# A change to a kernel

A Trainium2 kernel in raw Bass. Each change is traced through the code before it is run; then its result is given, and at the end why.

## The inputs

From the reference program:

~~~python
kernel_name = 'mk_conv_seq_d2_conv_nhwc256_r4_d6868b'
~~~

The reference program's inputs, by name, type and shape:

~~~text
x: float32 [1, 64, 64, 64]
L0_conv_sin_i: float32 [1, 64, 16]
L0_conv_cos_i: float32 [1, 64, 16]
L0_conv_sin_j: float32 [1, 64, 16]
L0_conv_cos_j: float32 [1, 64, 16]
L0_conv_gia: float32 [64]
L0_conv_bia: float32 [64]
L0_conv_gib: float32 [64]
L0_conv_bib: float32 [64]
L0_conv_Wq_i: float32 [64, 64]
L0_conv_Wkv_i: float32 [64, 128]
L0_conv_Wo_i: float32 [64, 64]
L0_conv_bo_i: float32 [64]
L0_conv_gja: float32 [64]
L0_conv_bja: float32 [64]
L0_conv_gjb: float32 [64]
L0_conv_bjb: float32 [64]
L0_conv_Wq_j: float32 [64, 64]
L0_conv_Wkv_j: float32 [64, 128]
L0_conv_Wo_j: float32 [64, 64]
L0_conv_bo_j: float32 [64]
L1_conv_ln1_w: float32 [64]
L1_conv_ln1_b: float32 [64]
L1_conv_in_proj_w: float32 [328, 64]
L1_conv_conv_w: float32 [192, 4]
L1_conv_conv_b: float32 [192]
L1_conv_dt_bias: float32 [8]
L1_conv_A_log: float32 [8]
L1_conv_D_param: float32 [8]
L1_conv_ssm_norm_w: float32 [128]
L1_conv_out_proj_w: float32 [64, 128]
L1_conv_ff_g: float32 [64]
L1_conv_ff_v: float32 [64, 64]
L1_conv_ff_b: float32 [64]
L1_conv_ln2_w: float32 [64]
L1_conv_ln2_b: float32 [64]
L1_conv_fc1_g: float32 [64]
L1_conv_fc1_v: float32 [64, 64]
L1_conv_fc1_b: float32 [64]
L1_conv_fc2_g: float32 [64]
L1_conv_fc2_v: float32 [64, 64]
L1_conv_fc2_b: float32 [64]
~~~

## The kernel

This version passes the check below. Parts that the changes do not touch are left out, as marked.

~~~python
from contextlib import ExitStack
import numpy as np
import concourse.bass as bass
from concourse import mybir
F32 = mybir.dt.float32
ALU = mybir.AluOpType
ACT = mybir.ActivationFunctionType
AX = mybir.AxisListType.X
P = 128
GRID = 64
DIM = 64
HEADS, HD = 4, 16
SSM_H, SSM_P, STATE = 8, 16, 32
INNER = SSM_H * SSM_P
LN_EPS = 1e-5
TILES = GRID // 2
CT = 8
CHUNKS = TILES // CT
# ... lines 19 to 25 stand in the diff
              cos_i=CW, sin_i=CW, w_xbc=INNER + 2 * STATE, tap_a=INNER + 2 * STATE, tap_b=INNER + 2 * STATE,
              w_dt=SSM_H, w_z=2 * P, w_out=2 * P, norm_w=2 * P, ff_vt=DIM, fc1_vt=P, fc2_vt=P,
              ff_v=DIM, fc1_v=DIM, fc2_v=DIM, conv_bx=INNER, dt_bias=SSM_H, a_log=SSM_H, d_par=SSM_H)
COLS = dict(ga_j=1, ba_j=1, gb_j=1, bb_j=1, ga_i=1, ba_i=1, gb_i=1, bb_i=1, bo_j=1, bo_i=1, ln1_w=1,
            ln1_b=1, ln2_w=1, ln2_b=1, ff_g=1, ff_b=1, fc1_g=1, fc1_b=1, fc2_g=1, fc2_b=1, conv_bbc=1)
def offsets(widths):
    at, out = 0, {}
    for name, w in widths.items():
# ... lines 34 to 50 stand in the diff
        elif n == 3:
            a, b, c = [], [("k", 3)], [("bo", 0)]
# ... lines 53 to 59 stand in the diff
        c += [("ut", q) for q in range(CHUNKS) if UT_STEP[q] == n]
        c += [("xt", q) for q in range(CHUNKS) if XT_STEP[q] == n]
        c += [("xp", k) for k, at in enumerate(XP_STEP) if at == n]
        steps[n] = (a, b, c)
    return steps
GROUPS = ((0, 8), (8, 16), (16, 24), (24, 28), (28, 32))
SQUARE_STEP = (20, 22, 27, 31, 33)
PROJ_STEP = (22, 24, 29, 32, 34)
NORM_STEP = (25, 27, 32, 35, 37)
MLP_STEPS = ((28, 29, 30), (28, 30, 31), (36, 37, 38), (37, 38, 39), (38, 39, 40))
TAIL_STEP = 33
# ... lines 71 to 77 stand in the diff
    steps = {m: [] for m in range(SSM_STEPS)}
    for m in range(TILES // 2 - len(XP_STEP)):
        steps[m].append(("xp", len(XP_STEP) + m))
    for c in range(1, CHUNKS):
        steps[CT * (c - 1) + 2].append(("bc", c))
        steps[CT * (c - 1) + 4].append(("z0", c))
        steps[CT * (c - 1) + 5].append(("z1", c))
    for o in range(len(GROUPS)):
        steps[PROJ_STEP[o]] += [("ms", o), ("op", o)]
        steps[PROJ_STEP[o] + 1].append(("yo", o))
    for o in range(len(GROUPS)):
        for kind, at in zip(("f1", "f2", "fo"), MLP_STEPS[o]):
            steps[at].append((kind, o))
        steps[NORM_STEP[o]].append(("ht", o))
    return before, steps
def ring_plan(order, tail_at, scan_at):
    side, before, held, turn = [], [], [None, None, None], 0
    for r, use in enumerate(order[:tail_at + 2]):
        kind = use[0]
        if use in (("q", 0), ("k", 1)):
            banks = ()
        elif kind in ("k", "q", "v"):
            banks = (0, 1)
        elif kind in ("xr", "wo", "yt", "fold", "bo"):
# ... lines 102 to 106 left out
        before.append([u for u in dict.fromkeys(held[b] for b in banks) if u])
# ... lines 108 to 110 left out
def build(nc, x, consts, params, cols, out):
# ... lines 112 to 122 left out
    x_v = x.rearrange("o (u t i) j c -> t i j (o u) c", t=2, i=2)
    x_rows = x.rearrange("o i (h j) c -> h (o i) (j c)", h=2)
    out_v = out.rearrange("o (u t i) j c -> t i j (o u) c", t=2, i=2)
    turned = nc.dram_tensor("attention_j_turned", (GRID, GRID, DIM), F32, kind="Internal").ap()
    turned_w = turned.rearrange("i (m g a k) c -> a m g i k c", m=2, g=CHUNKS, a=2)
    turned_r = turned.rearrange("(u t i) j c -> t i j u c", t=2, i=2)
    with ExitStack() as ctx:
        def sb(name, shape, where=ctx):
            return where.enter_context(nc.sbuf_tensor(name, shape, F32))
        def sem(name):
            return ctx.enter_context(nc.semaphore(name))
        ring = ctx.enter_context(nc.psum_tensor("ring", [P, 3 * CW], F32))
        score = ctx.enter_context(nc.psum_tensor("score", [P, 2 * CW], F32))
        p_turn = ctx.enter_context(nc.psum_tensor("p_turn", [P, 2 * CW], F32))
        oz = ctx.enter_context(nc.psum_tensor("oz", [P, CW], F32))
        RING = [ring[:, CW * b:CW * b + CW] for b in range(3)]
        SCORE, PT = ([t[:, CW * b:CW * b + CW] for b in range(2)] for t in (score, p_turn))
# ... lines 140 to 148 left out
        def cst(name):
            return c_sb[:, co[name][0]:co[name][1]]
# ... lines 151 to 155 left out
        x_tok = sb("x_tok", [P, 16, 2 * DIM])
        back = sb("back", [P, 16, 2 * DIM])
# ... lines 158 to 165 left out
        y_t = sb("y_t", [P, 2, CHUNKS, CW])
# ... lines 167 to 188 left out
        q_rot = sb("q_rot", [P, 2, CW], att)
        k_bd = sb("k_bd", [P, 2, 2, CW], att)
        v_bd = sb("v_bd", [P, 2, CT * HEADS, 2 * HD], att)
# ... lines 192 to 195 left out
        z_log = sb("z_log", [P, 2, CW // 2], att)
        z_inv = sb("z_inv", [P, 2, CW // 2], att)
        o_t = sb("o_t", [P, 2, CW], att)
        wo_b = sb("wo_b", [P, CW], att)
        wo_e = sb("wo_e", [P, CW], att)
        rot_cos = sb("rot_cos", [P, 2, CW], att)
        rot_sin = sb("rot_sin", [P, 2, CW], att)
        rot_swap = sb("rot_swap", [P, 2, CW], att)
        k_rot = sb("k_rot", [P, CW], att)
        spare = sb("spare", [P, CW], att)
        y_tok = sb("y_tok", [P, CHUNKS, CW], att)
# ... lines 207 to 209 left out
        b_c = sb("b_c", [P, 2, CW], ssm)
        b_s = sb("b_s", [2 * STATE, 2, CW], ssm)
        c_s = sb("c_s", [2 * STATE, 2, CW], ssm)
        z_s = sb("z_s", [P, 2, 2, CT, GRID], ssm)
# ... lines 214 to 219 left out
        y_g = sb("y_g", [P, CHUNKS, 2, CT, GRID], ssm)
        u2 = sb("u2", [P, CHUNKS, CW], ssm)
# ... lines 222 to 225 left out
        dt_tmp = y_t[:, 0, 0:3, :].rearrange("p a n -> p (a n)")[:, 0:5 * TILES * SSM_H].rearrange("p (k n) -> p k n", k=5)
        xth = [ap.rearrange("p (t n) -> p t n", t=4) for ap in (y_t[:, 1, 0, :], y_t[:, 0, 3, :])]
        y_sq = y_t[:, 0, 0:2, :]
        y_n, y_o = y_t[:, 0, 2, :], y_t[:, 0, 3, :]
        flat_back = [back[:, 4 * k:4 * k + 4, :].rearrange("p u n -> p (u n)") for k in range(4)]
        h_t, f_1 = flat_back[0:2], flat_back[2:4]
        rms_r, z_th, f_2, rms_l = y_t[:, 1, 0, :], y_t[:, 1, 1:3, :], y_t[:, 1, 1:3, :], y_t[:, 1, 3, :]
# ... lines 233 to 236 left out
        turned_out = sem("turned_out")
        out_done = sem("out_done")
        eps_set = sem("eps_set")
        v_zeroed = sem("v_zeroed")
# ... lines 241 to 246 stand in the diff
        taps_ready = sem("taps_ready")
        out_scaled = sem("out_scaled")
        out_folded = sem("out_folded")
        w_out_ready = sem("w_out_ready")
# ... lines 251 to 262 left out
        ln_centred = sem("ln_centred")
# ... lines 264 to 273 left out
        k_added = sem("k_added")
        k_ready = sem("k_ready")
# ... lines 276 to 334 left out
        x_in = sem("x_in")
        back_in = [sem(f"back_in{q}") for q in range(CHUNKS)]
# ... lines 337 to 367 left out
        def x_of(layer, q):
            return x_tok[:, 4 * q:4 * q + 4, :].rearrange("p u n -> p (u n)")
        def groups(ap):
            return ap.rearrange("p (a c) -> p a c", c=DIM)
# ... lines 372 to 378 left out
        def middle(use):
            return pair_of(use)[:, CW // 2:3 * CW // 2]
        def half_of(use, r):
            return pair_of(use)[:, CW // 2 * (r + 1):CW // 2 * (r + 2)]
        def outer_half(use, r):
            return pair_of(use)[:, 3 * CW // 2 * r:3 * CW // 2 * r + CW // 2]
        def outer(use):
            return pair_of(use)[:, 0:2 * CW].rearrange("p (x n) -> p x n", x=4)[:, 0:4:3, :]
        def weight(ap, d, name):
            return ap[:, DIM * WEIGHTS[d][name]:DIM * WEIGHTS[d][name] + DIM]
        def bias_at(d, name):
            at = BIASES[d] + WEIGHTS[d][name]
            return b_att[:, at:at + 1]
# ... lines 392 to 401 left out
        def wide(ap, n=CT):
# ... lines 403 to 405 left out
        HALVES = [(tau, ip) for tau in range(2) for ip in range(2)]
        def part_of(tile, q, tau, ip):
            return tile[64 * tau:64 * tau + 64, 4 * q:4 * q + 4, DIM * ip:DIM * ip + DIM]
        def store(eng, o, tau):
            first, end = GROUPS[o]
            for ip in range(2):
                eng.dma_start(out_v[tau, ip, :, first // 2:end // 2],
                              x_tok[64 * tau:64 * tau + 64, first // 2:end // 2, DIM * ip:DIM * ip + DIM]).then_inc(out_done, 16)
        @block.sync
        def _(sp):
            first, late = po["wqkv_i"][0], po["cos_i"][0]
            for a in range(CHUNKS):
                sp.dma_start(x_rows_of(a)[0:64, :], x_rows[0, :, CW * a:CW * a + CW]).then_inc(xa_in[a], 16)
                if a == 0:
                    sp.dma_start(p_sb[:, :first], params[:, :first]).then_inc(params_in, 16)
                    sp.dma_start(l_sb[:, :], cols).then_inc(cols_in, 16)
            sp.dma_start(p_sb[:, first:late], params[:, first:late]).then_inc(mid_in, 16)
            sp.dma_start(p_sb[:, late:], params[:, late:]).then_inc(late_in, 16)
            def swap(g, slot):
                sp.wait_ge(rotated, 4 * g + 2 * slot + 2)
# ... lines 426 to 450 stand in the diff
                for dst, half, shift in ((ut_a, 1, 1), (ut_b, 0, 2), (ut_b, 1, 3)):
                    for m in range(2):
                        src = u2[64 * m:64 * m + 64, q, :].rearrange("p (t j) -> p t j", j=GRID)
                        sp.dma_start(dst[64 * half:64 * half + 64, CT * q:CT * q + CT, m, shift:GRID],
                                     src[:, :, 0:GRID - shift]).then_inc(ut_in[q], 16)
            for o in range(len(GROUPS)):
                sp.wait_ge(o_added, o + 1)
                store(sp, o, 0)
                if o < CHUNKS - 2:
                    store(sp, o, 1)
            sp.wait_ge(out_done, 64 * len(GROUPS))
        @block.tensor
        def _(pe):
            def mm(dst, lhsT, rhs, start=True, stop=True):
                return pe.matmul(dst, lhsT, rhs, start=start, stop=stop, skip_group_check=True)
            def turn(dst, src, n=4):
# ... lines 467 to 472 stand in the diff
                w = par("wqkv_" + "ji"[d])
                for name in WEIGHTS[d]:
                    at = BIASES[d] + WEIGHTS[d][name]
                    b = col(("ba_" if name in ("q", "qs") else "bb_") + "ji"[d])
                    for m in range(2 if name != "v" else 0):
                        rows = slice(64 * m, 64 * m + 64)
                        last = mm(oz[rows, at:at + 1], weight(w, d, name)[rows, :], b[rows, :])
                if d == 1:
                    for e in range(2):
                        at = BIASES[e] + WEIGHTS[e]["v"]
# ... lines 483 to 488 stand in the diff
                tail = 2 + len(DEC)
                if r >= tail_at + tail:
                    drained(pe, order[r - tail])
# ... lines 492 to 497 left out
            def att_use(use):
# ... lines 499 to 510 left out
                if kind in ("q", "k"):
                    for r in range(2):
                        for a in range(2):
                            last = mm(half_of(use, r)[64 * a:64 * a + 64, :], weight(w_att[d][64 * r:64 * r + 64, :], d, kind),
                                      xn_cols(d, c, r, a))
                    if g == 0:
                        for r in range(2):
                            for a in range(2):
                                last = mm(outer_half(use, r)[64 * a:64 * a + 64, :],
                                          weight(w_att[d][64 * r:64 * r + 64, :], d, kind + "s"), xn_cols(d, c, r, a))
                elif kind == "v" and d == 0:
                    for k in range(2):
                        for a in range(2):
                            for u in range(2):
                                last = mm(half_of(use, u)[:, DIM * (2 * k + a):DIM * (2 * k + a) + DIM],
                                          xn_cols(0, c, u, a)[:, P * k:P * k + P], weight(w_att[d][64 * u:64 * u + 64, :], d, "v"))
                elif kind == "v":
                    for u in range(2):
                        for k in range(2):
                            for a in range(2):
                                for m in range(2):
                                    for r in range(2):
                                        row = 64 * m + 32 * r
                                        last = mm(half_of(use, u)[row:row + 32, DIM * (2 * k + a):DIM * (2 * k + a) + DIM],
                                                  xn_i[64 * r:64 * r + 64, 16 * c + 8 * u + 4 * k + 2 * a + m, :],
                                                  weight(w_att[d][64 * r:64 * r + 64, :], d, "v"))
                elif kind == "xr":
                    pe.wait_ge(ln_done, g + 1)
                    last = turn(dst, xhat[:, g % 2, :])
                elif kind == "bo":
                    pe.wait_ge(mid_in, 16)
                    pe.wait_ge(bias_here, 2)
                    for d in range(2):
                        at = BIASES[d] + WEIGHTS[d]["v"]
                        last = mm(dst[:, d:d + 1], par("wo_" + "ji"[d]), b_att[:, at:at + 1])
                elif kind == "wo":
                    pe.wait_ge(o_ready, 2 * g + 2)
                    pe.wait_ge(mid_in, 16)
                    last = mm(dst[:, :], par("wo_j" if d == 0 else "wo_i"), o_t[:, g % 2, :])
# ... lines 550 to 560 left out
            def ssm_use(use):
                kind, c = use
                dst = take(use)
                if kind == "xt":
                    pe.wait_ge(y_ready, CHUNKS + c + 1)
                    last = turn(dst, y_t[:, 1, c, :])
# ... lines 567 to 569 left out
                elif kind == "bc":
                    pe.wait_ge(ut_in[c], 96)
                    pe.wait_ge(ut_here, 2 * c + 2)
                    for half, (w, u) in enumerate(((w_bca, ut_a), (w_bcb, ut_b))):
                        for part in range(2):
                            for m in range(2):
                                row = 64 * part + 32 * m
                                last = mm(dst[row:row + 32, :], w[:, STATE * part:STATE * part + STATE],
                                          u[:, CT * c:CT * c + CT, m, :], start=half == 0, stop=half == 1)
                elif kind in ("z0", "z1"):
                    hh = int(kind[1])
                    last = mm(dst[:, :], par("w_z")[:, P * hh:P * hh + P], u2[:, c, :])
                elif kind == "xp":
                    pe.wait_ge(ut_in[2 * c // CT], 96)
                    pe.wait_ge(ut_here, 2 * (2 * c // CT) + 2)
                    pe.wait_ge(taps_ready, 5)
                    for k in range(2):
                        t, w = 2 * c + k, INNER + SSM_H
                        mm(dst[:, w * k:w * k + INNER], ut_b[:, t, :, :].rearrange("p s j -> p (s j)"), w_xb[:, :],
                           start=True, stop=False)
                        last = mm(dst[:, w * k:w * k + w], ut_a[:, t, :, :].rearrange("p s j -> p (s j)"), w_xdt[:, :],
                                  start=False, stop=True)
                elif kind == "ms":
# ... lines 593 to 597 left out
                    for hh in range(1 if c < CHUNKS - 1 else 2):
                        last = mm(dst[:, 0:w.stop - w.start], cst("mean_bd"), y_sq[:, hh, w], start=hh == 0,
                                  stop=c < CHUNKS - 1 or hh == 1)
                elif kind == "op":
                    w = in_chunk(c)
                    pe.wait_ge(gated, GROUPS[c][1] // 4)
                    for hh in range(2):
                        last = mm(dst[:, 0:w.stop - w.start], w_ofd[:, hh, :, :].rearrange("p s c -> p (s c)"),
                                  y_g[:, GROUPS[c][0] // CT, hh, :, :].rearrange("p t j -> p (t j)")[:, w], start=hh == 0, stop=hh == 1)
# ... lines 607 to 612 left out
                elif kind == "f1":
                    w = in_chunk(c)
                    pe.wait_ge(h_ready, c + 1)
                    last = mm(dst[:, 0:w.stop - w.start], par("fc1_vt"), h_t[side(c)][:, w])
                elif kind == "f2":
                    w = in_chunk(c)
                    pe.wait_ge(f1_ready, c + 1)
                    last = mm(dst[:, 0:w.stop - w.start], par("fc2_vt"), f_1[side(c)][:, w])
                elif kind == "fo":
                    pe.wait_ge(f2_ready, c + 1)
                    last = turn(dst, f_2[:, side(c), in_chunk(c)], (GROUPS[c][1] - GROUPS[c][0]) // 2)
# ... lines 624 to 632 stand in the diff
                    g, u = divmod(n, 2)
                    if u == 0:
                        pe.wait_ge(q_ready, g + 1)
                        pe.wait_ge(k_ready, 2 * g + 2)
                    if n >= 1:
                        pe.wait_ge(s_centred, n)
                    for k in range(2):
                        for m in range(2):
                            at = CW // 2 * u + P * k + GRID * m
                            for a in range(2):
                                for hp in range(2):
                                    rows = slice(64 * a + 32 * hp, 64 * a + 32 * hp + 32)
                                    dst = SCORE[hp][64 * a:64 * a + 64, 256 * k:256 * k + 256]
                                    last = mm(dst.rearrange("p (r m j) -> p m r j", r=2, m=2)[:, m], q_rot[rows, g % 2, at:at + GRID],
                                              k_bd[rows, g % 2, :, at:at + GRID])
                    last.then_inc(scored, 1)
                for use in att_slots[n][0]:
                    att_use(use)
                if 1 <= n <= UNITS:
# ... lines 652 to 655 left out
                    for hp in range(2):
                        if e >= 1:
                            pe.wait_ge(p_copied, 2 * e + hp - 1)
                        turn(PT[hp], prob[:, e % 2, 4 * hp:4 * hp + 4, :].rearrange("p k n -> p (k n)")).then_inc(p_turned, 1)
                for use in att_slots[n][1]:
                    att_use(use)
                if 1 <= n <= UNITS:
# ... lines 663 to 669 left out
                    else:
                        pe.wait_ge(bias_here, 2)
                    pts = prob_t[:, e % 2, :, :].rearrange("p (hp k r) n -> p hp r k n", hp=2, k=2)
                    for k in range(2):
                        for a in range(2):
                            for h in range(HEADS):
                                mm(OUT[32 * h:32 * h + 32, P * k + GRID * a:P * k + GRID * a + GRID],
                                   v_bd[:, g % 2, 16 * u + 8 * k + 4 * a + h, :], pts[:, h // 2, h % 2, k, GRID * a:GRID * a + GRID])
                    for h in range(HEADS):
                        last = mm(OUT_Z[32 * h:32 * h + 32, :], cst("v_mask"), pts[:, h // 2, h % 2, :, :])
                    last.then_inc(av_done, 1)
                for use in att_slots[n][2]:
                    att_use(use)
            for use in ssm_before:
                ssm_use(use)
            for m in range(SSM_STEPS):
                if m < TILES:
# ... lines 687 to 689 left out
                    mm(DEC[m % LAPS][:, :], cst("later"), a_msk[:, m % LAPS, :, :].rearrange("p h t -> p (h t)"))\
                        .then_inc(decayed, 1)
                e = m - 2
                if 0 <= e < TILES:
# ... lines 694 to 701 left out
                    for hh in range(2):
                        at = P * (e % 4) + GRID * hh
# ... lines 704 to 711 left out
                if m < TILES and m % 4 == 0:
# ... lines 713 to 720 left out
                    for t in range(4):
                        at = GRID * ((m + t) % CT)
# ... lines 723 to 744 left out
        def ln_mean(v, m):
# ... lines 746 to 749 left out
            v.tensor_scalar(ln_n[:, m, 0:n], ln_s[:, m, 0:n], -1.0 / DIM, None, ALU.mult).then_inc(ln_negmean, 1)
        def ln_centre(v, m):
# ... lines 752 to 754 left out
            v.tensor_tensor(groups(cen[:, m % 2, 0:w]), groups(src), deep(ln_n[:, m, 0:n], DIM), ALU.add).then_inc(ln_centred, 1)
        def ln_scalar_a(a, m):
            n, w = ln_shape(m)
            a.wait_ge(ln_centred, m + 1)
# ... lines 759 to 761 left out
        def ln_vector_b(v, m):
            n, w = ln_shape(m)
            v.wait_ge(ln_squared, m + 1)
            v.tensor_reduce(ln_v[:, m, 0:n], groups(sqr[:, m % 2, 0:w]), AX, ALU.add).then_inc(ln_var, 1)
        def ln_scalar_b(a, m):
            n, w = ln_shape(m)
            a.wait_ge(ln_var, m + 1)
            a.activation(ln_l[:, m, 0:n], ln_v[:, m, 0:n], ACT.Ln, bias=eps_col[:, 0:1], scale=1.0 / DIM).then_inc(ln_log, 1)
            a.wait_ge(ln_log, m + 1)
            a.activation(ln_r[:, m, 0:n], ln_l[:, m, 0:n], ACT.Exp, scale=-0.5).then_inc(ln_rstd, 1)
        def ln_vector_c(v, m):
            n, w = ln_shape(m)
            v.wait_ge(ln_rstd, m + 1)
            if m >= 2:
                wait_ln_turned(v, m - 2)
            v.tensor_tensor(groups(xhat[:, m % 2, 0:w]), groups(cen[:, m % 2, 0:w]), deep(ln_r[:, m, 0:n], DIM), ALU.mult)\
                .then_inc(ln_done, 1)
        def k_sum(engine, g):
# ... lines 780 to 783 left out
            engine.tensor_tensor(in_order(d, k_rot[:, :]), as_made(d, rot_cos[:, 0, :]), as_made(d, rot_swap[:, 0, :]),
                                 ALU.add if g else ALU.subtract)\
                .then_inc(k_added, 1)
# ... lines 787 to 791 left out
            engine.tensor_tensor(in_order(d, q_rot[:, g % 2, :]), as_made(d, rot_cos[:, 1, :]), as_made(d, rot_swap[:, 1, :]),
                                 ALU.add if g else ALU.subtract)\
                .then_inc(q_ready, 1)
        def k_mask(engine, g, r):
# ... lines 796 to 801 stand in the diff
            v.wait_ge(xa_in[0], 32)
            ln_vector_a(v, 0)
            ln_vector_b(v, 0)
            ln_vector_c(v, 0)
            v.wait_ge(bias_made, 1)
# ... lines 807 to 813 stand in the diff
            v.wait_ge(params_in, 16)
            def late_weights():
                v.wait_ge(late_in, 16)
# ... lines 817 to 828 left out
            def late_scales():
# ... lines 830 to 835 left out
                v.tensor_tensor(d_ident[:, :, :], wide(cst("ident2"), SSM_H), deep(d_half[:, :], GRID), ALU.mult)\
# ... lines 837 to 870 left out
            def att_use(use):
                kind, g = use
                if kind in ("k", "q"):
                    slot = ("k", "q").index(kind)
                    filled(v, use)
                    d = g // CHUNKS
                    if g >= 1:
                        v.wait_ge((k_added, q_ready)[slot], g)
                    if g >= 2:
                        v.wait_ge((k_swapped, q_swapped)[slot], 32 * (g - 1))
                    if d == 1:
                        v.wait_ge(sin_signed, 2)
                        v.wait_ge(late_in, 16)
                    bias = bias_at(d, kind)
                    v.scalar_tensor_tensor(rot_cos[:, slot, :].rearrange("p (t j) -> p t j", j=GRID),
                                           middle(use).rearrange("p (t j) -> p t j", j=GRID), bias, table_of(d, par("cos_" + "ji"[d])),
                                           ALU.add, ALU.mult).then_inc(rotated, 1)
                    if g >= 1:
                        v.scalar_tensor_tensor(rot_sin[:, slot, :].rearrange("p (t j) -> p t j", j=GRID),
                                               middle(use).rearrange("p (t j) -> p t j", j=GRID), bias, table_of(d, sin_s[d][:, 0:(GRID, CW)[d]]),
                                               ALU.add, ALU.mult).then_inc(rotated, 1)
                    else:
                        v.scalar_tensor_tensor(rot_swap[:, slot, :].rearrange("p (r n) -> p r n", r=2), outer(use),
                                               bias_at(d, kind + "s"),
                                               wide(sin_s[0][:, :], 2),
                                               ALU.add, ALU.mult).then_inc(rotated, 1)
                elif kind == "bo":
                    src = filled(v, use)
                    for d in range(2):
                        v.tensor_tensor(bo_v[:, d:d + 1], src[:, d:d + 1], col("bo_" + "ji"[d]), ALU.add).then_inc(bo_ready, 1)
                elif kind == "xt":
                    src = filled(v, use)
                    v.wait_ge(x_halved, g + 1)
                    v.scalar_tensor_tensor(x_of(0, g), src[:, :], 0.5, flat_back[g], ALU.mult, ALU.add).then_inc(x1_ready, 1)
                    v.wait_ge(x1_ready, g + 1)
                    ln_vector_a(v, CHUNKS + g)
                elif kind == "xp":
                    xp_use(g)
                elif kind == "fold":
                    src = filled(v, use)
                    for hh in range(2):
                        for s in range(2):
                            last = v.tensor_scalar(w_ofd[:, hh, s, :], src[:, DIM * hh:DIM * hh + DIM],
                                                   cst("sp_mask")[:, s:s + 1], None, ALU.mult)
                    last.then_inc(w_out_ready, 1)
            for use in att_steps[-1]:
# ... lines 917 to 925 stand in the diff
                if n < UNITS:
                    v.wait_ge(scored, n + 1)
                    sc = score[:, :].rearrange("p (h j) -> p h j", j=GRID)
                    v.tensor_reduce(s_max[:, n % 2, :], sc, AX, ALU.max).then_inc(s_maxed, 1)
                e = n - 2
                if 0 <= e < UNITS:
                    g, u = divmod(e, 2)
                    v.wait_ge(z_inverted, e + 1)
                    if u == 0 and g >= 2:
                        filled(v, ("wo", g - 2))
                    v.tensor_tensor(o_t[:, g % 2, CW // 2 * u:CW // 2 * (u + 1)], OUT, z_inv[:, e % 2, :], ALU.mult).then_inc(o_ready, 1)
# ... lines 937 to 942 left out
                if n == 1:
                    ln_vector_c(v, 2)
                    v.wait_ge(xa_in[3], 32)
                    ln_vector_a(v, 3)
                for use in att_steps[n]:
                    if use[0] in ("k", "q"):
                        att_use(use)
                if n == 0:
                    v.wait_ge(xa_in[2], 32)
                    ln_vector_a(v, 2)
                    ln_vector_b(v, 2)
                if n == 2:
                    ln_vector_b(v, 3)
                    ln_vector_c(v, 3)
                g, odd = divmod(n, 2)
                c = g - 2
                if (0 <= c < ATT_CHUNKS - 1) if odd else c == ATT_CHUNKS - 1:
                    v.wait_ge(wo_biased, c + 1)
                    v.scalar_tensor_tensor(y_t[:, c // CHUNKS, c % CHUNKS, :], wo_e[:, :], 1.0, wo_b[:, :], ALU.min, ALU.add)\
                        .then_inc(y_ready, 1)
# ... lines 963 to 969 stand in the diff
                for q in range(CHUNKS):
                    if n == XT_STEP[q] + 1:
                        ln_vector_b(v, CHUNKS + q)
                    if n == UT_STEP[q] - 1:
                        ln_vector_c(v, CHUNKS + q)
                if n == XT_STEP[0] + 1:
                    filled(v, ("v", ATT_CHUNKS - 1))
                    v.wait_ge(turned_out, 64 * CHUNKS)
# ... lines 978 to 980 left out
                if n == DT_STEP:
                    softplus_a(0)
                if n == DT_STEP + 1:
                    softplus_b(0)
                if n == DT_STEP + 2:
# ... lines 986 to 1001 left out
            def x_silu(k):
                v.wait_ge(xth_ready, k + 1)
                at = xv[:, 4 * k:4 * k + 4, :].rearrange("p t n -> p (t n)")
                v.scalar_tensor_tensor(at, xth[k % 2].rearrange("p t n -> p (t n)"), 1.0, at, ALU.add, ALU.mult)\
# ... lines 1006 to 1011 left out
            for m in range(SSM_STEPS):
# ... lines 1013 to 1065 left out
                if m < TILES and m % 4 == 0:
# ... lines 1067 to 1070 left out
                    v.tensor_tensor(g_m[:, k % 2, :, :], GB[k % 2].rearrange("p (t j) -> p t j", j=GRID),
                                    wide(cst("tri_quarter"), 4), ALU.mult).then_inc(g_masked, 1)
# ... lines 1073 to 1077 left out
        def _(a):
            for q in range(CHUNKS):
                a.dma_start(x_rows_of(q)[64:128, :], x_rows[1, :, CW * q:CW * q + CW]).then_inc(xa_in[q], 16)
# ... lines 1081 to 1086 left out
            ln_scalar_b(a, 0)
            def late_weights():
# ... lines 1089 to 1093 left out
                a.activation(nrm_r[:, :], nrm_l[:, :], ACT.Exp, scale=-0.5).then_inc(nrm_rs, 1)
            def att_use(use):
                kind, g = use
                if kind == "v":
                    filled(a, use)
                    if g >= 2:
                        a.wait_ge(av_done, 2 * (g - 2) + 2)
                    else:
                        a.wait_ge(v_zeroed, 1)
                    for m in range(2):
                        rows = slice(64 * m, 64 * m + 64)
                        a.activation(v_bd[rows, g % 2, :, HD * m:HD * m + HD], middle(use)[rows, :].rearrange("p (t d) -> p t d", d=HD),
                                     ACT.Identity).then_inc(v_ready, 1)
                elif kind == "xr":
                    src = filled(a, use)
                    a.activation(xn_j[:, 4 * g:4 * g + 4, :, :].rearrange("p k h i -> p (k h i)"), src[:, :], ACT.Identity)\
                        .then_inc(xn_ready, 1)
                elif kind == "wo":
                    src = filled(a, use)
                    if g >= 1:
                        a.wait_ge(y_ready, g)
                    bias = bo_v[:, g // CHUNKS:g // CHUNKS + 1]
                    e, b = wo_e[:, :], wo_b[:, :]
                    a.wait_ge(bo_ready, 2)
                    if g >= CHUNKS:
                        src = src.rearrange("p (k r j) -> p k r j", k=CT, r=2)
                        e, b = (ap.rearrange("p (k j r) -> p k r j", k=CT, r=2) for ap in (e, b))
                    a.activation(e, src, ACT.Exp, bias=bias).then_inc(wo_exped, 1)
                    a.wait_ge(wo_exped, g + 1)
                    a.activation(b, src, ACT.Relu, bias=bias).then_inc(wo_biased, 1)
                elif kind == "ut":
                    src = filled(a, use)
                    a.wait_ge(turned_out, 64 * CHUNKS)
                    a.activation(u2[:, g, :], src[:, :], ACT.Identity, bias=col("ln1_b"), scale=col("ln1_w")).then_inc(u2_ready, 1)
                    a.wait_ge(u2_ready, g + 1)
                    for m in range(2):
                        a.activation(ut_a[0:64, CT * g:CT * g + CT, m, :],
                                     u2[64 * m:64 * m + 64, g, :].rearrange("p (t j) -> p t j", j=GRID), ACT.Identity)\
                            .then_inc(ut_here, 1)
                elif kind == "yt":
                    src = filled(a, use)
                    a.activation(y_tok[:, g, :], src[:, :], ACT.Identity).then_inc(y_turned, 1)
            def softplus_a(part):
# ... lines 1137 to 1139 left out
                a.activation(dt_fin[:, 0, cols_of], dt_tmp[:, 1, cols_of], ACT.Exp, scale=-1.0).then_inc(dt_act, 1)
            def softplus_b(part):
                cols_of = slice(SSM_H * DT_PARTS[part][0], SSM_H * DT_PARTS[part][1])
                a.wait_ge(dt_chain, 6 * part + 2)
# ... lines 1144 to 1162 stand in the diff
                    if e >= 2:
                        a.wait_ge(av_done, e - 1)
                    for hp in range(2):
                        a.wait_ge(p_turned, 2 * e + hp + 1)
                        a.activation(prob_t[:, e % 2, 4 * hp:4 * hp + 4, :].rearrange("p k n -> p (k n)"), PT[hp], ACT.Identity)\
# ... lines 1168 to 1173 stand in the diff
                        a.wait_ge(p_turned, 2 * n - 2)
                    a.activation(prob[:, n % 2, :, :].rearrange("p k n -> p (k n)"),
                                 s_cen[:, n % 2, :, :].rearrange("p h j -> p (h j)"), ACT.Exp).then_inc(exped, 1)
                if 0 <= e < UNITS:
# ... lines 1178 to 1182 left out
                    a.activation(z_inv[:, e % 2, :], z_log[:, e % 2, :], ACT.Exp, scale=-1.0).then_inc(z_inverted, 1)
                if n == 2:
                    ln_scalar_b(a, 3)
                for use in att_slots[n][2]:
                    att_use(use)
                if n == 0:
                    ln_scalar_a(a, 2)
                    ln_scalar_b(a, 2)
                if n == 1:
                    ln_scalar_a(a, 3)
                if n == FOLD_STEP:
                    late_weights()
                if n == DT_STEP:
                    softplus_a(0)
                if n == DT_STEP + 1:
                    softplus_b(0)
                for q in range(CHUNKS):
                    if n == XT_STEP[q]:
                        ln_scalar_a(a, CHUNKS + q)
                    if n == XT_STEP[q] + 1:
                        ln_scalar_b(a, CHUNKS + q)
            def bc_use(c):
# ... lines 1205 to 1207 left out
                a.activation(b_c[:, 0, :], src[:, :], ACT.Identity, bias=col("conv_bbc")).then_inc(bc_biased, 1)
                a.wait_ge(bc_biased, c + 1)
                a.activation(b_c[:, 1, :], b_c[:, 0, :], ACT.Tanh, scale=0.5).then_inc(bc_tanh, 1)
            def z_use(use):
# ... lines 1212 to 1215 left out
                a.activation(z_th[:, hh, :], src[:, :], ACT.Tanh, scale=0.5).then_inc(z_tanh, 1)
            def x_tanh(k):
# ... lines 1218 to 1220 left out
                a.activation(xth[k % 2], xv[:, 4 * k:4 * k + 4, :], ACT.Tanh, scale=0.5).then_inc(xth_ready, 1)
            def spread_x(k):
# ... lines 1223 to 1225 left out
                for s in range(2):
                    rows = slice(64 * s, 64 * s + 64)
                    a.activation(x_bd[rows, k % 2, :, :, s, :].rearrange("p t h n -> p (t h) n"),
                                 xv[rows, 4 * k:4 * k + 4, :].rearrange("p t (h n) -> p (t h) n", h=SSM_H), ACT.Identity)\
# ... lines 1230 to 1237 left out
            for m in range(SSM_STEPS):
# ... lines 1239 to 1243 left out
                for use in ssm_steps[m]:
# ... lines 1245 to 1249 left out
                    elif kind == "ms":
# ... lines 1251 to 1260 left out
                        a.activation(rms_r[:, w], rms_l[:, w], ACT.Exp, scale=-0.5).then_inc(rms_ready, 1)
                    elif kind == "ht":
                        w = in_chunk(c)
                        a.activation(h_t[side(c)][:, w], filled(a, use)[:, 0:w.stop - w.start], ACT.Identity,
                                     bias=col("ln2_b"), scale=col("ln2_w")).then_inc(h_ready, 1)
                    elif kind == "f1":
# ... lines 1267 to 1269 left out
                        a.activation(f_1[side(c)][:, w], src, ACT.Gelu, bias=col("fc1_b"), scale=nrm_g[:, 1:2]).then_inc(f1_ready, 1)
# ... lines 1271 to 1284 left out
                for o, (first, end) in enumerate(GROUPS):
                    if m == SQUARE_STEP[o]:
# ... lines 1287 to 1289 left out
                        a.activation(y_sq[:, :, in_chunk(o)],
                                     y_g[:, first // CT, :, :, :].rearrange("p h t j -> p h (t j)")[:, :, in_chunk(o)],
                                     ACT.Square).then_inc(y_squared, 1)
                    if m == NORM_STEP[o] - 1:
                        ln_scalar_b(a, 2 * CHUNKS + o)
# ... lines 1295 to 1298 left out
        def _(gp):
            gp.wait_ge(params_in, 16)
            gp.wait_ge(cols_in, 16)
            def scale_weights(d):
                n, mid, end = "ji"[d], DIM * WEIGHTS[d]["k"], DIM * len(WEIGHTS[d])
# ... lines 1304 to 1308 left out
            gp.tensor_scalar(sin_s[0][:, :].rearrange("p (t j) -> p t j", j=GRID), wide(par("sin_j"), CT // 2), cst("swap_sign"), None,
                             ALU.mult).then_inc(sin_signed, 1)
            def rotary(g):
                if g >= 2:
                    gp.wait_ge(k_ready, 2 * g)
                k_sum(gp, g)
# ... lines 1315 to 1322 stand in the diff
                gp.tensor_copy(xn_i[:, :, :].rearrange("p i (h k) -> p k h i", h=2)[:, 4 * q:4 * q + 4], xn_j[:, 4 * q:4 * q + 4, :, :])\
                    .then_inc(xi_ready, 1)
            gp.memset(v_bd[:, :, :, :], 0.0).then_inc(v_zeroed, 1)
            gp.wait_ge(mid_in, 16)
# ... lines 1327 to 1329 left out
            gp.wait_ge(k_ready, 2)
            for g in range(1, ATT_CHUNKS):
# ... lines 1332 to 1334 left out
                if g == 2:
                    gp.wait_ge(late_in, 16)
                    gp.tensor_scalar(sin_s[1][:, :], par("sin_i"), cst("swap_sign"), None, ALU.mult).then_inc(sin_signed, 1)
# ... lines 1338 to 1344 stand in the diff
                gp.tensor_tensor(quarter, quarter, x_of(0, q), ALU.add).then_inc(x_halved, 1)
            gp.wait_ge(y_ready, ATT_CHUNKS)
            gp.memset(dtx[:, :, :, :, :, :], 0.0).then_inc(ssm_zeroed, 1)
# ... lines 1348 to 1360 left out
            for m in range(SSM_STEPS):
                if m < TILES:
# ... lines 1363 to 1367 left out
                    gp.tensor_tensor(a_msk[:, m % LAPS, :, :], deep(dt_fin[:, 0, SSM_H * m:SSM_H * (m + 1)], GRID),
                                     wide(cst("tri"), SSM_H), ALU.mult).then_inc(a_masked, 1)
                    before, count = a_masked, m + 1
                for k, sp in {1: ((0, 0), (0, 1))}.get(m, (((m + 1) // 4, (m + 1) % 4),) if m >= 3 and (m + 1) % 4 < 2 else ()):
                    if k < TILES // 4:
                        gp.wait_ge(before, count)
                        scale_x(k, sp)
                        before, count = dtx_ready, 2 * k + sp + 1
# ... lines 1376 to 1381 left out
def constants():
# ... lines 1383 to 1390 left out
    put("head_mask", (pos[:, None] // HD % 2) == np.arange(2)[None, :])
# ... lines 1392 to 1398 left out
    sp = row // SSM_P % 2
    put("mean_bd", (sp[:, None] == half[None, :]) / INNER)
    put("sp_mask", sp[:, None] == np.arange(2)[None, :])
# ... lines 1402 to 1408 left out
def pack(inp):
# ... lines 1410 to 1420 left out
    for d in "ji":
# ... lines 1422 to 1427 left out
        wo = l0(f"Wo_{d}").reshape(HD, HEADS, DIM).transpose(1, 0, 2).reshape(DIM, DIM)
        put(f"wo_{d}", two(wo).reshape(2, HEADS, HD, P).transpose(1, 0, 2, 3).reshape(P, P))
        at = np.arange(GRID) if d == "j" else np.concatenate([np.tile(np.arange(r, GRID, 2), CT) for r in range(2)])
# ... lines 1431 to 1465 left out
def kernel(**inputs):
# ... lines 1467 to 1469 left out
    params, cols = pack(inp)
# ... lines 1471 to 1477 left out
~~~

## The check

Each version is built for the chip and then run in the instruction-level simulator with its race detector on. The run must end, and the outputs must be finite and agree with the reference within bounds. A version can fail by a data race, a semaphore race, a deadlock, NaN or inf, wrong values, a read of memory that it has not written, or a refusal by the build. The simulator fills memory that was never written with NaN and refuses most reads of bytes that still belong to an earlier tile. The race detector takes semaphore waits and drains, with what follows from them, as order. Queue order serves between TensorE's matmuls and transposes, except in the row-tile case below; on another engine it does not order a compute instruction's write after an earlier compute instruction's read, whatever the distance. It also counts as data races, when nothing orders them, two engines on one PSUM bank and 32-partition quadrant, reads included; two matmuls from different row tiles of one tiling mode into one bank and quadrant; and two Pool instructions in which different Q7 cores both read or both write the same 16 partitions, the cores being counted from each operand's start partition. A wait on an engine's compute instruction covers its earlier compute instructions. Most reads of SBUF or PSUM bytes last written under another tensor's name are refused, padding included.

## Change 1, to the kernel above

~~~diff
--- before.py
+++ after.py
@@ -19,7 +19,7 @@
 CW = CT * GRID
 ATT_CHUNKS = 2 * CHUNKS
 UNITS = 2 * ATT_CHUNKS
-ATT_STEPS = 26
+ATT_STEPS = 25
 CONSTS = dict(ident=P, swap_sign=1, head_mask=2, v_mask=2 * HD, tri=GRID, tri_quarter=GRID,
               later=P, ident2=GRID, mean_bd=P, sp_mask=2)
 PARAMS = dict(wqkv_j=5 * DIM, cos_j=GRID, sin_j=GRID, wqkv_i=3 * DIM, wo_j=P, wo_i=P, v_wide_j=P, v_wide_i=P,
@@ -34,17 +34,19 @@
         out[name] = (at, at + w)
         at += w
     return out, at
-FOLD_STEP = 8
+FOLD_STEP = 9
 WEIGHTS = (dict(q=0, qs=1, k=2, ks=3, v=4), dict(q=0, k=1, v=2))
 BIASES = (0, 5)
-XT_STEP = (16, 17, 18, 20)
-UT_STEP = (18, 19, 20, 22)
-XP_STEP = (19, 19, 20, 20, 21, 21, 22, 22)
+XT_STEP = (14, 16, 18, 19)
+UT_STEP = (16, 18, 20, 21)
+XP_STEP = (18, 18, 19, 19, 20, 20, 21, 21)
 def attention_uses():
-    steps = {-1: ([("xr", 0), ("k", 0), ("q", 0), ("v", 0), ("xr", 1), ("k", 1)], [], [])}
+    steps = {-1: ([("xr", 0), ("k", 0), ("q", 0), ("v", 0)], [], [])}
     for n in range(ATT_STEPS):
         g, odd = divmod(n, 2)
-        if n == 1:
+        if n == 0:
+            a, b, c = [("xr", 1), ("k", 1), ("q", 1)], [], []
+        elif n == 1:
             a, b, c = [], [], [("xr", 2), ("k", 2)]
         elif n == 2:
             a, b, c = [], [("q", 2)], [("v", 1), ("xr", 3)]
@@ -53,7 +55,7 @@
         elif odd:
             a, b, c = [("wo", g - 2)] if g - 2 < ATT_CHUNKS - 1 else [], [("k", g + 2)], []
         else:
-            a, b, c = [("wo", g - 2)] if g - 2 == ATT_CHUNKS - 1 else [], [("q", g + 1)], [("v", g), ("yt", g - 3)] if n else []
+            a, b, c = [("wo", g - 2)] if g - 2 == ATT_CHUNKS - 1 else [], [("q", g + 1)], [("v", g), ("yt", g - 3)]
         a, b, c = ([(kind, k) for kind, k in uses if 0 <= k < (CHUNKS if kind == "yt" else ATT_CHUNKS)] for uses in (a, b, c))
         if n == FOLD_STEP:
             c.append(("fold", 0))
@@ -71,7 +73,7 @@
 SSM_STEPS = 41
 LAPS = 3
 SOFTPLUS_STEP = 8
-DT_STEP = 23
+DT_STEP = 22
 DT_PARTS = ((0, 2 * len(XP_STEP)), (2 * len(XP_STEP), TILES))
 def ssm_uses():
     before = [("bc", 0), ("z0", 0), ("z1", 0)]
@@ -241,6 +243,7 @@
         sin_signed = sem("sin_signed")
         late_in = sem("late_in")
         mid_in = sem("mid_in")
+        blank_set = sem("blank_set")
         w_scaled = sem("w_scaled")
         bias_made = sem("bias_made")
         bias_here = sem("bias_here")
@@ -426,25 +429,36 @@
                 sp.wait_ge((k_added, q_ready)[slot], g)
                 for odd in range(2):
                     sp.dma_start(rot_swap[odd:P:2, slot, :], rot_sin[1 - odd:P:2, slot, :]).then_inc((k_swapped, q_swapped)[slot], 16)
+            def tokens(q):
+                for tau, ip in HALVES:
+                    sp.dma_start(part_of(x_tok, q, tau, ip), x_v[tau, ip, :, 4 * q:4 * q + 4]).then_inc(x_in, 16)
+            def turned_back(g):
+                sp.wait_ge(turned_out, 64 * g + 64)
+                for tau, ip in HALVES:
+                    for m in range(2):
+                        at = GRID // 2 * m + CT * g
+                        sp.dma_start(back[64 * tau + at:64 * tau + at + CT, :, DIM * ip:DIM * ip + DIM], turned_r[tau, ip, at:at + CT])\
+                            .then_inc(back_in[g], 16)
+            tokens(0)
+            tokens(1)
             for g in range(1, CHUNKS):
                 swap(g, 0)
                 swap(g, 1)
-            for q in range(CHUNKS):
-                for tau, ip in HALVES:
-                    sp.dma_start(part_of(x_tok, q, tau, ip), x_v[tau, ip, :, 4 * q:4 * q + 4]).then_inc(x_in, 16)
+                if g < 3:
+                    tokens(g + 1)
+            sp.wait_ge(ln_centred, CHUNKS)
             for g in range(CHUNKS):
                 swap(CHUNKS + g, 0)
                 swap(CHUNKS + g, 1)
+                if g >= 1:
+                    turned_back(g - 1)
                 sp.wait_ge(y_turned, g + 1)
                 for a in range(2):
                     for m in range(2):
                         sp.dma_start(turned_w[a, m, g],
                                      y_tok[64 * a:64 * a + 64, g, :].rearrange("p (k m c) -> p k m c", k=4, m=2)[:, :, m, :])\
                             .then_inc(turned_out, 16)
-            sp.wait_ge(turned_out, 64 * CHUNKS)
-            for q in range(CHUNKS):
-                for tau, ip in HALVES:
-                    sp.dma_start(part_of(back, q, tau, ip), turned_r[tau, ip, :, 4 * q:4 * q + 4]).then_inc(back_in[q], 16)
+            turned_back(CHUNKS - 1)
             sp.wait_ge(u_starts, 3)
             for q in range(CHUNKS):
                 sp.wait_ge(u2_ready, q + 1)
@@ -467,6 +481,11 @@
                 for k in range(n):
                     last = pe.transpose(dst[:, P * k:P * k + P], src[:, P * k:P * k + P], cst("ident"))
                 return last
+            def blank(n, cols):
+                for _ in range(n):
+                    mm(PT[1][:, 0:cols], y_t[:, 1, 3, 0:P], y_t[:, 1, 3, 0:cols])
+            pe.wait_ge(blank_set, 1)
+            blank(4, CW)
             pe.wait_ge(cols_in, 16)
             pe.wait_ge(params_in, 16)
             def biases(d):
@@ -483,6 +502,7 @@
                         last = mm(oz[:, at:at + 1], par("v_wide_" + "ji"[e])[0:64, :], col("bb_" + "ji"[e])[0:64, :])
                 last.then_inc(bias_made, 1)
             biases(0)
+            blank(2, CW)
             pe.wait_ge(ident_in, 16)
             def take(use):
                 r = ring_at[use]
@@ -624,9 +644,13 @@
                 last.then_inc(ring_filled, 1)
             for use in att_steps[-1]:
                 att_use(use)
-                if use == ("v", 0):
+                if use == ("xr", 0):
+                    blank(1, CW // 2)
+                if use == ("q", 0):
                     pe.wait_ge(mid_in, 16)
                     biases(1)
+                if use == ("v", 0):
+                    blank(1, CW)
             pe.wait_ge(consts_in, 16)
             for n in range(ATT_STEPS):
                 if n < UNITS:
@@ -796,6 +820,7 @@
             engine.tensor_scalar(k_bd[:, g % 2, r, :], k_rot[:, :], cst("head_mask")[:, r:r + 1], None, ALU.mult).then_inc(k_ready, 1)
         @block.vector
         def _(v):
+            v.memset(y_t[:, 1, 3, :], 0.0).then_inc(blank_set, 1)
             v.memset(eps_col[:, 0:1], LN_EPS)
             v.memset(eps_col[:, 1:2], 4 * LN_EPS)
             v.memset(eps_col[:, 2:3], 0.0).then_inc(eps_set, 1)
@@ -807,7 +832,6 @@
             v.tensor_copy(b_att[:, 0:4], oz[:, 0:4]).then_inc(bias_here, 1)
             v.wait_ge(xa_in[1], 32)
             ln_vector_a(v, 1)
-            ln_vector_b(v, 1)
             v.wait_ge(sin_signed, 1)
             v.wait_ge(bias_here, 1)
             v.wait_ge(consts_in, 16)
@@ -917,9 +941,10 @@
                 att_use(use)
                 if use == ("k", 0):
                     k_sum(v, 0)
-                    ln_vector_c(v, 1)
                 if use == ("q", 0):
                     q_sum(v, 0)
+            ln_vector_b(v, 1)
+            ln_vector_c(v, 1)
             v.wait_ge(bias_made, 2)
             v.tensor_copy(b_att[:, 4:8], oz[:, 4:8]).then_inc(bias_here, 1)
             for n in range(ATT_STEPS):
@@ -963,7 +988,7 @@
                 for use in att_steps[n]:
                     if use[0] not in ("k", "q"):
                         att_use(use)
-                if n == FOLD_STEP - 1:
+                if n == FOLD_STEP - 2:
                     late_weights()
                 if n == FOLD_STEP + 1:
                     late_scales()
@@ -1144,19 +1169,17 @@
                 a.activation(dt_tmp[:, 2, cols_of], dt_fin[:, 1, cols_of], ACT.Ln).then_inc(dt_act, 1)
                 a.wait_ge(dt_act, 3 * part + 2)
                 a.activation(dt_tmp[:, 4, cols_of], dt_tmp[:, 2, cols_of], ACT.Exp, scale=-1.0).then_inc(dt_act, 1)
+            def k_masks(g):
+                a.wait_ge(k_added, g + 1)
+                for r in range(2):
+                    a.activation(k_bd[:, g, r, :], k_rot[:, :], ACT.Identity, scale=cst("head_mask")[:, r:r + 1]).then_inc(k_ready, 1)
             for use in att_steps[-1]:
                 if use == ("k", 0):
                     ln_scalar_a(a, 1)
-                    ln_scalar_b(a, 1)
                     a.wait_ge(consts_in, 16)
-                    a.wait_ge(k_added, 1)
-                    for r in range(2):
-                        a.activation(k_bd[:, 0, r, :], k_rot[:, :], ACT.Identity, scale=cst("head_mask")[:, r:r + 1]).then_inc(k_ready, 1)
-                if use == ("xr", 1):
-                    att_use(use)
-                    att_use(("v", 0))
-                elif use != ("v", 0):
-                    att_use(use)
+                    k_masks(0)
+                att_use(use)
+            ln_scalar_b(a, 1)
             for n in range(ATT_STEPS):
                 e = n - 1
                 if 0 <= e < UNITS:
@@ -1168,6 +1191,8 @@
                             .then_inc(p_copied, 1)
                 for use in att_slots[n][0] + att_slots[n][1]:
                     att_use(use)
+                if n == 1:
+                    k_masks(1)
                 if n < UNITS:
                     a.wait_ge(s_centred, n + 1)
                     if n >= 2:
@@ -1315,8 +1340,8 @@
                 gp.wait_ge(k_added, g + 1)
                 if g >= 2:
                     gp.wait_ge(scored, 2 * (g - 1))
-                for r in range(2):
-                    k_mask(gp, g, r)
+                    for r in range(2):
+                        k_mask(gp, g, r)
                 q_sum(gp, g)
             def copy_xn(q):
                 gp.wait_ge(xn_ready, q + 1)
@@ -1338,7 +1363,9 @@
             gp.wait_ge(q_ready, ATT_CHUNKS)
             for q in range(CHUNKS):
                 quarter = back[:, 4 * q:4 * q + 4, :].rearrange("p u n -> p (u n)")
-                gp.wait_ge(back_in[q], 64)
+                if q == 0:
+                    for g in range(CHUNKS):
+                        gp.wait_ge(back_in[g], 128)
                 gp.tensor_scalar(quarter, quarter, 0.5, -1.0, ALU.mult, ALU.add).then_inc(halved, 1)
                 gp.wait_ge(halved, q + 1)
                 gp.wait_ge(x_in, 64 * CHUNKS)
~~~

### Trace

1. The diff in order.
- `ATT_STEPS` becomes 25; `FOLD_STEP`, `XT_STEP`, `UT_STEP`, `XP_STEP` and `DT_STEP` shift.
- The uses `("xr",1)`, `("k",1)` and `("q",1)` move from step -1 (q1 from the general even branch) to step 0, slot a.
- Semaphore `blank_set` is new.
- The sync queue loads `x_tok` early through `tokens`, and reloads `back` by chunk through `turned_back`, with `back_in[g]` counting to 128.
- PE gains `blank` matmuls from `y_t[:, 1, 3]` into `PT[1]`, and `biases(1)` moves from after `("v", 0)` to after `("q", 0)`. It writes the `oz` bank.
- Vector gains a memset of `y_t[:, 1, 3]` and does `ln_vector_b/c(v, 1)` after q0.
- Scalar gains `k_masks(1)`, and its chunk 0 masks become `k_masks(0)`; Pool masks only for g >= 2, and waits for all of `back_in`.

2. Step limits. UNITS is 16. The largest listed steps are `UT_STEP` 21 and `DT_STEP + 2` = 24, and the last trip is n = 24. Each use therefore still falls inside the loop. XP steps 18 to 21 against UT steps 16, 18, 20, 21: xp 0,1 need chunk 0, xp 6,7 need chunk 1 (`2 * c // CT`), put in at step 18. The order holds.

3. `turned_back`. `turned_w` splits j as `(m g a k)`, m=2, g=4, a=2, k=4, so chunk g covers j = 32m+8g to 32m+8g+7. `at = GRID // 2 * m + CT * g` gives 0 and 32 for g=0, 24 and 56 for g=3. These match what chunk g stored. Each store pass adds 4 x 16 = 64 to `turned_out`. At `sp.wait_ge(turned_out, 64 * g + 64)` the chunk g+1 stores are not yet issued, since `turned_back(g - 1)` precedes the stores of g. The count is exact. Two tau, two ip and two m give 8 x 16 = 128 on `back_in[g]`, which is what Pool waits for, all four before the first quarter. That also covers partitions that different g write in one quarter.

4. Early `tokens(0)` and `tokens(1)` write `x_tok` with no wait. Is `x_tok` where `x_rows_of` lives? Its definition is left out. The new `sp.wait_ge(ln_centred, CHUNKS)` before the writes into `back` fits rows kept in `back`. Nothing printed decides more.

5. The blanks read `y_t[:, 1, 3]`. The vector memset covers all 128 partitions and 512 columns and increments `blank_set`; PE has `pe.wait_ge(blank_set, 1)` first. The destination is fp32 PSUM, at most 512 columns, one bank, so the operands are legal. The next printed writer of that slice is `y_ready` chunk 7, far behind waits on later PE results. No fault here.

6. K masks. Chunk 0: `k_masks(0)` on Scalar takes `k_ready` to 2. Chunk 1: Pool's `rotary(1)` does `k_sum` and then `q_sum`, with no mask; Scalar's `k_masks(1)` at n=1 waits `k_added` 2 and takes `k_ready` to 4. Pool g=2 waits `k_ready` 4 before `k_sum`, so `k_rot` is read before its rewrite, and its own increments begin after 4. PE needs `k_ready` 4 only at n=2. Scalar at n=1 waits `p_turned` for unit 0's transposes, which also stand behind PE's slot a of n=0. Is there a cycle? V's k1 and q1 at n=0 need PE's slot a of n=0, which needs xr1 from Scalar's slot a of n=0 and `ln_done` 2, set before the vector loop. The cycle does not form.

7. `("k", 1)` now runs on PE after the scores of n=0. `ring_plan` gives it `banks = ()`, so it lives outside the ring; `pair_of` is left out. If it lies in `p_turn`, the transposes at n=1 must follow V's read of k1, which now comes after `s_centred` 1. The four lines before those transposes are left out, so whether they wait for it cannot be told. This stays open.

8. `biases(1)`, moved. Who else touches `oz` near it? V does `v.wait_ge(bias_made, 1)` and then `v.tensor_copy(b_att[:, 0:4], oz[:, 0:4]).then_inc(bias_here, 1)`. `biases(1)` writes columns 5 and 6, with `rows` over both 64-partition halves, and the v columns 4 and 7 over all partitions. `oz` is [P, 512] fp32, one bank, so both touch one bank and the same quadrants. The Trainium skill's PSUM page says disjoint columns do not help: a VectorE read against a TensorE write in one bank and quadrant collides.

9. What orders the copy before `biases(1)`? The body of `biases` is fully printed and has no wait on `bias_here`. PE's path is `biases(0)`, `blank(2, CW)`, xr0 (waits `ln_done` 1), k0, q0, `pe.wait_ge(mid_in, 16)`, `biases(1)`.
- `ln_done` 1 comes from `ln_vector_c(v, 0)`, which V issues before the copy.
- k0 needs xr0 evacuated, which is Scalar's `xn_ready` 1. Scalar's xr0 use waits only for the ring fill; its `ln_scalar_a(a, 1)`, which does follow V's copy through `ln_centred` 2, is issued after xr0.
- `mid_in` is a DMA that the sync queue issues without a vector wait.
- `bias_here` 2 is awaited by PE only later.

10. Could q0 itself bring the order? In `ring_plan`, `if use in (("q", 0), ("k", 1)): banks = ()`, so `before` for q0 is empty and no drain is imposed. The `tail_at` clause of `take` concerns a much later r. Before the change `biases(1)` came after `("v", 0)`, with `banks = (0, 1)` held by k0; v0 thus waited for V's read of k0, which V issues after the copy and after `v.wait_ge(bias_here, 1)`. That chain was the order, and the move puts `biases(1)` in front of it. The first lines of PE's `att_use` are left out; the waits they need for q0 concern weights and `xn`, and no printed producer of those follows the copy.

11. The other end: V's second copy waits `bias_made` 2 and reads columns 4:8; PE's next `oz` use follows `bias_here` 2. That end is closed.

12. Weighing. Softer doubts are k1's home (step 7) and the early tokens (step 4), both resting on unseen lines. The firm one is V's read of `oz[:, 0:4]` against PE's `biases(1)` in the same bank, with no semaphore chain between them, early in the run. In time the copy would probably finish first, so values would look right, but the race detector counts only waits. The forecast is a data race on the `oz` PSUM bank.

Verdict before the run: it fails with a data race (chance of passing: 24 in 100).

### Result

The version failed with a data race.

~~~text
PsumBankConflict: PSUM bank conflict (core 0): PE WRITE(oz) and the earlier DVE READ(oz) both use PSUM bank 7, partitions 0-31, and nothing orders them: the earlier instruction is DVE instruction #10 and engine PE is only synchronized with DVE instructions through #9.
Prior Instruction I-2623 : DVE TensorCopy wait:S[bias_made]>=1 out=[dt.float32@b_att_set:[[8, 128], [1, 4]]] in=[dt.float32@oz_set:[[512, 128], [1, 4]]]  update:S[bias_here]++1
Current Instruction I-285 :  PE Matmult wait:S[mid_in]>=16 out=[dt.float32@oz_set+5:[[512, 64], [1, 1]]] in=[dt.float32@l_sb_set+5:[[21, 64], [1, 1]], dt.float32@p_sb_set+448:[[4192, 64], [1, 64]]] start_tensor_calc=True stop_tensor_calc=True tile_size=(64, 64) tile_position=(0, 0) 
~~~

## Trying a fix

Steps 8 and 9 found it: I-2623, DVE #10, reads oz for bias_here 1, while I-285 of biases(1) writes bank 7, synchronized only through #9. PE needs bias_here 1 first. Step 7's gap for k1, likely in p_turn, gets rotated 6 before the first transposes.

~~~diff
--- before.py
+++ after.py
@@ -649,4 +649,5 @@
                 if use == ("q", 0):
                     pe.wait_ge(mid_in, 16)
+                    pe.wait_ge(bias_here, 1)
                     biases(1)
                 if use == ("v", 0):
@@ -681,4 +682,6 @@
                         if e >= 1:
                             pe.wait_ge(p_copied, 2 * e + hp - 1)
+                        elif hp == 0:
+                            pe.wait_ge(rotated, 6)
                         turn(PT[hp], prob[:, e % 2, 4 * hp:4 * hp + 4, :].rearrange("p k n -> p (k n)")).then_inc(p_turned, 1)
                 for use in att_slots[n][1]:
~~~

From PE the copy needs only bias_made 1, so the wait on bias_here 1 cannot close a cycle, and the second increment follows biases(1). For rotated, k0, q0 and k1 add two each, so 6 covers both reads of k1, which need nothing from PE's trip n = 1. The remaining risk is a hidden fault at the early x_tok loads or the reload of back, whose surroundings are left out. Chance of passing: 77 in 100.

The patched version passed the check.

The run confirms the wait on `bias_here` as a cure for the race on `oz`; the patched version was not run on a chip. The `rotated` wait rests on a guess at k1's home and at the four lines left out before the transposes. Its need is not proven. If it is not needed, it is surplus order, or it repeats an order that the lines left out already give.

## Why change 1 failed

Disjoint columns do not help: the check counts two engines on one bank and 32-partition quadrant. In the passing kernel `biases(1)` stood after `("v", 0)`, and by the ring plan (partly left out, so likely) v0 waits for Vector's read of k0, which follows the copy. The Trainium skill's PSUM page says that such a meeting raises `PSUM_COLLISION` and that the colliding read mostly gets wrong data. It needs overlap in time, which nothing excludes but k0 and q0 make unlikely.

The trace in hindsight. The forecast was right, and by the true cause. Steps 8 to 10 decided it. The `ln_done` 1 of step 9 is the #9 of the message: four memsets, three of `ln_vector_a` (partly left out, so inferred from the count), one of `ln_vector_b`, then `ln_vector_c`.

Step 12 is false in "the race detector counts only waits": the check also takes drains, and queue order between TensorE's matmuls and transposes, except between different row tiles of one tiling mode in one bank and quadrant. The verdict is untouched, as no such order lies between these two engines.

Step 4 (home of `x_rows_of`), step 7 (home of k1) and part of step 10 rested on left-out lines. The patched version keeps the early tokens and passes, so in the simulator step 4's doubt closes. It also adds the wait on `rotated`, so its pass does not tell whether k1 was safe without it.

To carry over. When matmuls are moved earlier on PE, find which waits of the uses they used to follow ordered them after another engine's read or write of the same PSUM bank and quadrant; disjoint columns do not replace that order.
